# A change to a kernel

A Trainium2 kernel in Tile for eight cores. Each change is traced through the code before it is run; then its result is given, and at the end why.

## The inputs

From the reference program:

~~~python
kernel_name = 'mk_vit_tower_d1_tok_img768_r4_f9647e'
~~~

The reference program's inputs, by name, type and shape, before any split over the cores:

~~~text
x: bfloat16 [16, 3, 96, 96]
L0_tok_conv_w: bfloat16 [192, 3, 16, 16]
L0_tok_conv_b: bfloat16 [192]
L0_tok_pos_table: bfloat16 [1024, 192]
L0_attn_norm1_w: bfloat16 [192]
L0_attn_in_proj_W: bfloat16 [192, 1025]
L0_attn_conv_w: bfloat16 [640, 4]
L0_attn_conv_b: bfloat16 [640]
L0_attn_dt_bias: bfloat16 [1]
L0_attn_A_log: bfloat16 [1]
L0_attn_D: bfloat16 [1]
L0_attn_ssm_norm_w: bfloat16 [384]
L0_attn_out_proj_W: bfloat16 [384, 192]
L0_attn_norm2_w: bfloat16 [192]
L0_attn_mlp_W1: bfloat16 [192, 768]
L0_attn_mlp_W2: bfloat16 [768, 192]
L0_ffn_Wg: bfloat16 [192, 8]
L0_ffn_W1: bfloat16 [8, 192, 384]
L0_ffn_b1: bfloat16 [8, 384]
L0_ffn_W2: bfloat16 [8, 384, 192]
L0_ffn_b2: bfloat16 [8, 192]
~~~

## The kernel

This version passes the check below.

~~~python
import numpy as np
import concourse.bass as bass
from concourse import mybir
BF = mybir.dt.bfloat16
F32 = mybir.dt.float32
AF = mybir.ActivationFunctionType
OP = mybir.AluOpType
ET = mybir.EngineType
U = 76
G1 = 40
EPS = 1e-5
def input_shard_spec():
    return {"x": (("core_a", "core_b", "hbm"), None, None, None)}
def _consts():
    repa = np.zeros((128, U), np.float32)
    repb = np.zeros((128, U), np.float32)
    eq = np.zeros((128, U), np.float32)
    for im in range(2):
        o = im * G1
        for a in range(36):
            ph, pw = a // 6, a % 6
            (repb if pw >= 3 else repa)[(36 if ph >= 3 else 0) + a, o + a] = 1.0
            repa[72, o + a] = 1.0
            eq[o + a, o + a] = 1.0
    return np.concatenate([repa, repb, eq], axis=1)
def kernel(tc, ins, outs):
    nc = tc.nc
    V, S, P, PE, Y = nc.vector, nc.scalar, nc.gpsimd, nc.tensor, nc.sync
    import ml_dtypes
    cst_d = nc.inline_tensor(_consts().astype(ml_dtypes.bfloat16), name="cst_tab")
    NC = 3 * U
    with tc.sbuf_pool(name="sb", bufs=1) as sb, tc.psum_pool(name="ps", bufs=1) as ps, \
            tc.manual_schedule(engines={ET.PE, ET.Activation, ET.SP, ET.DVE, ET.Pool}):
        def st(shape, dt=BF, name=None):
            return sb.tile(shape, dt, name=name)
        def pt(shape, tag, dt=F32):
            return ps.tile(shape, dt, name=tag, tag=tag)
        def im2(ap):
            return ap.rearrange("p ... (b l) -> p ... b l", b=2)
        S.preload_act_table_set("natural_log_exp_and_others")
        cst = st([128, NC], name="cst")
        xs = st([112, 16 * U], name="xs")
        cw = st([96, 2, 768], name="cw")
        posb = st([73, 384], name="posb")
        wi = st([96, 2, 1025], name="wi")
        wd = st([96, 2], name="wd")
        cwk = st([128, 5, 4], name="cwk")
        cb = st([1, 640], name="cb")
        sc = st([U, 3], name="sc")
        n1 = st([96, 2], name="n1")
        n2 = st([96, 2], name="n2")
        nw = st([128, 3], name="nw")
        wo = st([128, 3, 192], name="wo")
        w1 = st([96, 2, 768], name="w1")
        w2 = st([128, 6, 192], name="w2")
        wg = st([96, 2, 8], name="wg")
        ew1 = st([97, 8, 2, 384], name="ew1")
        ew2 = st([128, 8, 3, 192], name="ew2")
        eb2 = st([8, 192], name="eb2")
        z0 = st([128, 512], name="z0")
        ones = st([128, 128], name="ones")
        V.memset(z0[:], 0.0)
        V.memset(ones[:], 1.0)
        V.memset(xs[0:32, 576:16 * G1], 0.0)
        V.memset(xs[32:64, :], 0.0)
        x = ins["x"]
        cwd = ins["L0_tok_conv_w"][:, :, :, :].rearrange("(a p) c i j -> p a (c i j)", p=96)
        pos = ins["L0_tok_pos_table"][:, :]
        def loadx(q, c, b):
            q.dma_start(out=xs[c * 16:(c + 1) * 16, b * 16 * G1:b * 16 * G1 + 576].rearrange("p (h w) -> p h w", h=6),
                        in_=x[b, c, :, :].rearrange("(ph i) w -> i ph w", i=16))
        Y.dma_start(out=cw[:, 0, :], in_=cwd[:, 0, :])
        Y.dma_start(out=cw[:, 1, :], in_=cwd[:, 1, :])
        for c in (1, 2):
            for b in range(2):
                loadx(Y, c, b)
        Y.dma_start(out=wd[:], in_=ins["L0_attn_in_proj_W"][:, 1024:1025].rearrange("(p c) n -> p (c n)", c=2))
        Y.dma_start(out=n1[:], in_=ins["L0_attn_norm1_w"][:].rearrange("(p c) -> p c", c=2))
        Y.dma_start(out=posb[72:73, 0:192], in_=ins["L0_tok_conv_b"][:].unsqueeze(0))
        Y.dma_start(out=cst[:], in_=cst_d[:, :])
        Y.dma_start(out=sc[:, 0:1], in_=ins["L0_attn_A_log"][:].unsqueeze(0).to_broadcast([U, 1]))
        Y.dma_start(out=sc[:, 2:3], in_=ins["L0_attn_dt_bias"][:].unsqueeze(0).to_broadcast([U, 1]))
        Y.dma_start(out=wi[:], in_=ins["L0_attn_in_proj_W"][:, :].rearrange("(p c) n -> p c n", c=2))
        Y.dma_start(out=cb[:], in_=ins["L0_attn_conv_b"][:].unsqueeze(0))
        Y.dma_start(out=sc[:, 1:2], in_=ins["L0_attn_D"][:].unsqueeze(0).to_broadcast([U, 1]))
        Y.dma_start(out=wo[:], in_=ins["L0_attn_out_proj_W"][:, :].rearrange("(c p) n -> p c n", c=3))
        Y.dma_start(out=nw[:], in_=ins["L0_attn_ssm_norm_w"][:].rearrange("(c p) -> p c", c=3))
        Y.dma_start(out=n2[:], in_=ins["L0_attn_norm2_w"][:].rearrange("(p c) -> p c", c=2))
        Y.dma_start(out=w1[:], in_=ins["L0_attn_mlp_W1"][:, :].rearrange("(p c) n -> p c n", c=2))
        Y.dma_start(out=w2[:], in_=ins["L0_attn_mlp_W2"][:, :].rearrange("(p c) n -> p c n", c=6))
        Y.dma_start(out=wg[:], in_=ins["L0_ffn_Wg"][:, :].rearrange("(p c) n -> p c n", c=2))
        Y.dma_start(out=eb2[:], in_=ins["L0_ffn_b2"][:, :])
        Y.dma_start(out=ew1[96:97, :, 0, :], in_=ins["L0_ffn_b1"][:, :].unsqueeze(0))
        for h in range(2):
            es = slice(4 * h, 4 * h + 4)
            Y.dma_start(out=ew1[0:96, es, :, :], in_=ins["L0_ffn_W1"][es, :, :].rearrange("e (p c) n -> p e c n", c=2))
        for h in range(2):
            es = slice(4 * h, 4 * h + 4)
            Y.dma_start(out=ew2[:, es, :, :], in_=ins["L0_ffn_W2"][es, :, :].rearrange("e (p c) n -> p e c n", c=3))
        loadx(P, 0, 0)
        loadx(P, 0, 1)
        ident = st([128, 128], name="ident")
        P.affine_select(ident[:], ones[:], [[-1, 128]], OP.is_equal, 0.0, base=0, channel_multiplier=1)
        idU = ident[0:U, 0:U]
        P.dma_start(out=cwk[:], in_=ins["L0_attn_conv_w"][:, :].rearrange("(q p) k -> p q k", p=128))
        for o in range(2):
            P.dma_start(out=posb[36 * o:36 * o + 36, :],
                        in_=bass.AP(pos.tensor, o * 32 * 192, [[160 * 192, 6], [5 * 192, 6], [1, 384]]))
        repA = cst[0:73, 0:U]
        repB = cst[0:72, U:2 * U]
        eq = cst[0:U, 2 * U:3 * U]
        bW = pt([128, 512], "bW")
        def warm(n, cols=128):
            for _ in range(n):
                PE.matmul(bW[:, 0:cols], z0[:, 0:128], z0[:, 0:cols], start=True, stop=True, skip_group_check=True)
        mh = st([U, 1], F32, name="mh")
        V.memset(mh[:], -0.5)
        ee = st([U, 1], F32, name="ee")
        V.memset(ee[:], float(np.e))
        epc = st([U, 1], F32, name="epc")
        V.memset(epc[:], EPS)
        ep2 = st([U, 1], F32, name="ep2")
        V.memset(ep2[:], EPS * EPS)
        onf = st([U, 96], F32, name="onf")
        V.memset(onf[:], 1.0)
        xr = st([128, 5, U + 3], name="xr")
        V.memset(xr[:, :, 0:3], 0.0)
        hg = st([128, 8, 3, U], name="hg")
        V.memset(hg[:, :, :, 36:G1], 0.0)
        xF = st([97, 2, U], name="xF")
        V.memset(xF[96:97, :, :], 1.0)
        def pow_rs(a, name):
            r = st([U, 1], F32, name=name)
            P.tensor_tensor(r[:], a, mh[:], OP.pow)
            return r
        def rstd(v, name, scale=1.0, eps=None):
            lv = st([U, 1], F32, name=name + "l")
            S.activation(lv[:], v, AF.Ln, scale=scale, bias=(epc if eps is None else eps)[:, 0:1])
            r = st([U, 1], F32, name=name)
            S.activation(r[:], lv[:], AF.Exp, scale=-0.5)
            return r
        dg = st([128, 5, 4, 128], name="dg")
        cwf = st([128, 5, 4], F32, name="cwf")
        def mkdg(eng, q, ks=range(4)):
            for k in ks:
                if eng is S:
                    S.activation(dg[:, q, k, :], ident[:], AF.Copy, scale=cwf[:, q, k:k + 1])
                else:
                    V.tensor_scalar(dg[:, q, k, :], ident[:], cwk[:, q, k:k + 1], None, OP.mult)
        pws = [pt([128, 8, 96], f"b{h}", BF) for h in range(3)]
        for h in range(3):
            PE.matmul(pws[h][:].rearrange("p j o -> p (j o)").bitcast(F32), z0[:, 0:128], z0[:, 0:384], start=True, stop=True)
        warm(2, 512)
        warm(1)
        wT = st([112, 8, 192], name="wT")
        for a in range(2):
            for j in range(8):
                for u in range(2):
                    bank = pws[0] if a == 0 else pws[1 + j // 4]
                    PE.transpose(bank[u * 64:u * 64 + 48, j, :], cw[:, a, u * 8 + j:768:16], ident[0:96, 0:96])
        warm(5)
        V.tensor_copy(wT[:, :, 0:96], pws[0][0:112, :, :])
        V.tensor_copy(xs[64:112, 0:16 * U - 8], xs[0:48, 8:16 * U])
        V.tensor_copy(cwf[:], cwk[:])
        mkdg(V, 3)
        mkdg(V, 4)
        mkdg(V, 1, range(2))
        S.copy(wT[:, 0:4, 96:192], pws[1][0:112, 0:4, :])
        S.copy(wT[:, 4:8, 96:192], pws[2][0:112, 4:8, :])
        def pdg(q, k):
            P.tensor_scalar(dg[:, q, k, :], ident[:], cwf[:, q, k:k + 1], 1.0, OP.mult, OP.mult)
        scf = st([U, 3], F32, name="scf")
        wdn = st([96, 2], F32, name="wdn")
        P.tensor_tensor(wdn[:], wd[:], n1[:], OP.mult)
        P.tensor_copy(scf[:, 0:1], sc[:, 0:1])
        aexp = st([U, 1], F32, name="aexp")
        P.tensor_tensor(aexp[:], ee[:], scf[:, 0:1], OP.pow)
        nae = st([U, 1], F32, name="nae")
        P.tensor_scalar(nae[:], aexp[:], -1.0, 0.0, OP.mult, OP.add)
        idf = st([U, U], F32, name="idf")
        P.tensor_copy(idf[:], idU)
        P.tensor_copy(scf[:, 2:3], sc[:, 2:3])
        for q_, k_ in ((1, 2), (1, 3), (2, 0)):
            pdg(q_, k_)
        dwd = st([96, 2, 96], name="dwd")
        pwB = pt([U, 2, 96], "b3")
        wB = st([U, 192], name="wB")
        H = pt([U, 192], "bH")
        for i, j in enumerate((0, 1, 2, 3, 4, 5, 6, 7)):
            PE.matmul(H[:], xs[:, j:16 * U:16], wT[:, j, :], start=(i == 0), stop=False)
        PE.matmul(H[:], repB, posb[0:72, 192:384], start=False, stop=False)
        PE.matmul(H[:], repA, posb[0:73, 0:192], start=False, stop=True)
        for c in range(2):
            S.activation(dwd[:, c, :], ident[0:96, 0:96], AF.Copy, scale=wdn[:, c:c + 1])
        mkdg(S, 0, range(0, 3))
        for c in range(2):
            PE.matmul(pwB[:, c, :], ones[0:96, 0:U], dwd[:, c, :], start=True, stop=True)
        S.copy(wB[:].rearrange("t (p c) -> t c p", c=2), pwB[:])
        mkdg(S, 0, range(3, 4))
        warm(8)
        st1 = st([U, 6], F32, name="st1")
        mv1 = st([U, 2], F32, name="mv1")
        V.bn_stats(st1[:], H[:])
        V.bn_aggr(mv1[:], st1[:])
        Hc = st([U, 192], F32, name="Hc")
        S.copy(Hc[:], H[:])
        r2 = rstd(mv1[:, 1:2], "r2", 1.0 + EPS, ep2)
        dm1 = st([U, U], F32, name="dm1")
        P.tensor_scalar(dm1[:], idU, mv1[:, 0:1], -1.0, OP.mult, OP.mult)
        junk0 = st([U, 192], name="junk0")
        sdt = st([U, 1], F32, name="sdt")
        V.scalar_tensor_tensor(junk0[:], Hc[:], mv1[:, 0:1], wB[:], OP.subtract, OP.mult, accum_out=sdt[:])
        d2 = st([U, U], name="d2")
        V.tensor_scalar(d2[:], idU, r2[:, 0:1], None, OP.mult)
        pT = pt([96, 2, U], "b0")
        Hcv = Hc[:].rearrange("t (p c) -> t c p", c=2)
        for c in range(2):
            PE.matmul(pT[:, c, :], Hcv[:, c, :], idf[:], start=(c == 0), stop=False, skip_group_check=True)
        warm(3)
        for c in range(2):
            PE.matmul(pT[:, c, :], onf[:, 0:96], dm1[:], start=False, stop=(c == 1), skip_group_check=True)
        hF = st([96, 2, U], name="hF")
        V.tensor_tensor(hF[:], pT[:], n1[:].unsqueeze(2).to_broadcast([96, 2, U]), OP.mult)
        xep = st([U, 1], F32, name="xep")
        S.activation(xep[:], sdt[:], AF.Exp, scale=r2[:, 0:1], bias=scf[:, 2:3])
        p1 = st([U, 1], F32, name="p1")
        V.tensor_scalar(p1[:], xep[:], 1e38, 1.0, OP.min, OP.add)
        xln = st([U, 1], F32, name="xln")
        S.activation(xln[:], p1[:], AF.Ln)
        xdt = st([U, 1], F32, name="xdt")
        V.tensor_scalar(xdt[:], sdt[:], r2[:, 0:1], scf[:, 2:3], OP.mult, OP.add)
        av = st([U, 1], F32, name="av")
        pdg(2, 1)
        P.tensor_tensor(av[:], p1[:], nae[:], OP.pow)
        dtc = st([U, 1], F32, name="dtc")
        S.preload_act_table_set("silu_and_others")
        pr = pt([128, 5, U], "b2")
        pR2 = pt([128, U], "b1")
        PE.matmul(pR2[:], ones[0:U, 0:128], d2[:], start=True, stop=True)
        warm(3)
        for q in (3, 4):
            for c in range(2):
                PE.matmul(pr[:, q, :], wi[:, c, 384 + q * 128:512 + q * 128], hF[:, c, :], start=(c == 0), stop=(c == 1))
        for q in (0, 1, 2):
            for c in range(2):
                PE.matmul(pr[:, q, :], wi[:, c, 384 + q * 128:512 + q * 128], hF[:, c, :], start=(c == 0), stop=(c == 1))
        pz = pt([128, 3, U], "b3")
        for c3 in range(3):
            for c in range(2):
                PE.matmul(pz[:, c3, :], wi[:, c, c3 * 128:c3 * 128 + 128], hF[:, c, :], start=(c == 0), stop=(c == 1))
        pBC = pt([128, 2, U], "b4")
        for q in range(2):
            PE.matmul(pBC[:, q, :], cb[0:1, 384 + q * 128:512 + q * 128], ones[0:1, 0:U], start=(q == 0), stop=False, skip_group_check=True)
        pX = [None] * 3
        pX[0] = pt([U, 128], "b5")
        PE.matmul(pX[0][:], ones[0:1, 0:U], cb[0:1, 0:128], start=True, stop=False)
        r2B = st([128, U], F32, name="r2B")
        V.tensor_copy(r2B[:], pR2[:])
        V.tensor_tensor(dtc[:], xdt[:], xln[:], OP.max)
        dav = st([U, U], F32, name="dav")
        P.tensor_scalar(dav[:], eq, av[:, 0:1], 1.0, OP.mult, OP.mult)
        ddt = st([U, U], F32, name="ddt")
        P.tensor_scalar(ddt[:], eq, dtc[:, 0:1], 1.0, OP.mult, OP.mult)
        def rb(n):
            return r2B[:].unsqueeze(1).to_broadcast([128, n, U])
        V.tensor_tensor(xr[:, 3:5, 3:], pr[:, 3:5, :], rb(2), OP.mult)
        V.tensor_tensor(xr[:, 0:3, 3:], pr[:, 0:3, :], rb(3), OP.mult)
        mkdg(V, 2, range(2, 4))
        for q in range(2):
            for k in range(4):
                PE.matmul(pBC[:, q, :], dg[:, 3 + q, k, :], xr[:, 3 + q, k:k + U], start=False, stop=(q == 1 and k == 3), skip_group_check=True)
        P.tensor_copy(scf[:, 1:2], sc[:, 1:2])
        dI = st([U, U], name="dI")
        P.tensor_scalar(dI[:], eq, scf[:, 1:2], 1.0, OP.mult, OP.mult)
        sB = st([128, 2, U], name="sB")
        S.activation(sB[:], pBC[:], AF.Silu)
        paB = pt([U, U], "b1")
        for q in range(3):
            if q:
                pX[q] = pt([U, 128], ("b0", "b2")[q - 1])
                PE.matmul(pX[q][:], ones[0:1, 0:U], cb[0:1, q * 128:(q + 1) * 128], start=True, stop=False)
            if q == 2:
                pG = pt([U, U], "b4")
                PE.matmul(pG[:], sB[:, 0, :], sB[:, 1, :], start=True, stop=True)
            for k in range(4):
                PE.matmul(pX[q][:], xr[:, q, k:k + U], dg[:, q, k, :], start=False, stop=(k == 3))
            if q == 0:
                PE.matmul(paB[:], onf[:, 0:U], dav[:], start=True, stop=True)
        zt = st([128, 3, U], name="zt")
        V.tensor_tensor(zt[:], pz[:], rb(3), OP.mult)
        Q = st([U, U], F32, name="Q")
        V.tensor_tensor_scan(Q[:], paB[:], ddt[:], 0.0, OP.mult, OP.add)
        M = st([U, U], name="M")
        V.tensor_tensor(M[:], pG[:], Q[:], OP.mult)
        py = pt([128, 3, U], "b1")
        sX = st([U, 384], name="sX")
        sZ = st([128, 3, U], name="sZ")
        for c in range(3):
            if c == 1:
                S.activation(sZ[:], zt[:], AF.Silu)
            S.activation(sX[:, c * 128:c * 128 + 128], pX[c][:], AF.Silu)
        S.preload_act_table_set("natural_log_exp_and_others")
        warm(4)
        for c in range(3):
            PE.matmul(py[:, c, :], sX[:, c * 128:c * 128 + 128], dI[:], start=True, stop=False)
            PE.matmul(py[:, c, :], sX[:, c * 128:c * 128 + 128], M[:], start=False, stop=True)
        warm(5)
        g = st([128, 3, U], name="g")
        V.tensor_tensor(g[:], py[:], sZ[:], OP.mult)
        sq = st([128, 3, U], name="sq")
        V.tensor_tensor(sq[:], g[:], g[:], OP.mult)
        nwf = st([128, 3], F32, name="nwf")
        P.tensor_copy(nwf[:], nw[:])
        wop = st([128, 3, 192], name="wop")
        for c in range(3):
            P.tensor_scalar(wop[:, c, :], wo[:, c, :], nwf[:, c:c + 1], 1.0, OP.mult, OP.mult)
        a1 = st([U, 1], F32, name="a1")
        P.tensor_scalar(a1[:], mv1[:, 1:2], 1.0, EPS, OP.mult, OP.add)
        r1 = pow_rs(a1[:], "r1")
        iot = st([U, 8], F32, name="iot")
        P.iota(iot[:], [[1, 8]], base=0, channel_multiplier=0, allow_small_or_imprecise_dtypes=True)
        u = st([U, 192], name="u")
        V.tensor_scalar(u[:], Hc[:], mv1[:, 0:1], r1[:, 0:1], OP.subtract, OP.mult)
        pmo = pt([U, 192], "b3")
        pss = pt([U, 1], "b5")
        for c in range(3):
            if c == 2:
                for k in range(3):
                    PE.matmul(pss[:], sq[:, k, :], ones[:, 0:1], start=(k == 0), stop=(k == 2))
            PE.matmul(pmo[:], g[:, c, :], wop[:, c, :], start=(c == 0), stop=(c == 2))
        wgs = pt([96, 8], "b0")
        for c in range(2):
            PE.matmul(wgs[:], ones[0:96, 0:96], wg[:, c, :], start=(c == 0), stop=(c == 1))
        warm(11)
        r3 = rstd(pss[:], "r3", 1.0 / 384)
        v = st([U, 192], name="v")
        V.scalar_tensor_tensor(v[:], pmo[:], r3[:, 0:1], u[:], OP.mult, OP.add)
        junk = st([U, 192], name="junk")
        svv = st([U, 1], F32, name="svv")
        S.activation(junk[:], v[:], AF.Square, scale=float(192 ** -0.5), accum_out=svv[:])
        r4 = rstd(svv[:], "r4")
        S.preload_act_table_set("gelu_and_others")
        pR = pt([96, 2, U], "b4")
        vv = v[:].rearrange("t (p c) -> t c p", c=2)
        for c in range(2):
            PE.matmul(pR[:, c, :], vv[:, c, :], idU, start=True, stop=True)
        warm(6)
        rF = st([96, 2, U], name="rF")
        V.tensor_tensor(rF[:], pR[:], n2[:].unsqueeze(2).to_broadcast([96, 2, U]), OP.mult)
        d4 = st([U, U], name="d4")
        V.tensor_scalar(d4[:], idU, r4[:, 0:1], None, OP.mult)
        wgc = st([96, 2, 8], F32, name="wgc")
        for c in range(2):
            V.scalar_tensor_tensor(wgc[:, c, :], wgs[:], -1.0 / 192, wg[:, c, :], OP.mult, OP.add)
        gm = st([128, 6, U], name="gm")
        pms = []
        pR4 = pt([128, U], "b2")
        for h in range(2):
            pm = pt([128, 3, U], f"b{5 - 5 * h}")
            pms.append(pm)
            for k in range(3):
                c6 = 3 * h + k
                for c in range(2):
                    PE.matmul(pm[:, k, :], w1[:, c, c6:768:6], rF[:, c, :], start=(c == 0), stop=(c == 1))
            if h == 0:
                PE.matmul(pR4[:], ones[0:U, 0:128], d4[:], start=True, stop=True)
        r4B = st([128, U], F32, name="r4B")
        V.tensor_copy(r4B[:], pR4[:])
        pmr = st([128, 6, U], name="pmr")
        for h in range(2):
            V.tensor_tensor(pmr[:, 3 * h:3 * h + 3, :], pms[h][:], r4B[:].unsqueeze(1).to_broadcast([128, 3, U]), OP.mult)
            S.activation(gm[:, 3 * h:3 * h + 3, :], pmr[:, 3 * h:3 * h + 3, :], AF.Gelu)
        S.preload_act_table_set("natural_log_exp_and_others")
        warm(10)
        for c6 in range(6):
            PE.matmul(H[:], gm[:, c6, :], w2[:, c6, :], start=False, stop=(c6 == 5), skip_group_check=True)
        st2 = st([U, 6], F32, name="st2")
        mv2 = st([U, 2], F32, name="mv2")
        half = st([8, 8, 128], name="half")
        P.memset(half[:], 0.5)
        sel = st([8, 8, 128], name="sel")
        P.affine_select(sel[:], half[:], [[-1, 8], [0, 128]], OP.is_equal, 0.0, base=0, channel_multiplier=1)
        eb2h = st([8, 192], name="eb2h")
        P.tensor_scalar(eb2h[:], eb2[:], 0.5, 1.0, OP.mult, OP.mult)
        V.bn_stats(st2[:], H[:])
        h32 = st([U, 192], F32, name="h32")
        V.tensor_copy(h32[:], H[:])
        V.bn_aggr(mv2[:], st2[:])
        r5 = rstd(mv2[:, 1:2], "r5")
        S.preload_act_table_set("gelu_and_others")
        ph32 = pt([96, 2, U], "b2")
        h32v = h32[:].rearrange("t (p c) -> t c p", c=2)
        warm(8)
        for c in range(2):
            PE.transpose(ph32[:, c, :], h32v[:, c, :], idf[:])
        hc2 = st([U, 192], name="hc2")
        V.tensor_scalar(hc2[:], h32[:], mv2[:, 0:1], None, OP.subtract)
        d5 = st([U, U], name="d5")
        V.tensor_scalar(d5[:], idU, r5[:, 0:1], None, OP.mult)
        hT = st([96, 2, U], F32, name="hT")
        V.tensor_copy(hT[:], ph32[:])
        pL = pt([96, 2, U], "b4")
        hc2v = hc2[:].rearrange("t (p c) -> t c p", c=2)
        warm(8)
        for c in range(2):
            PE.matmul(pL[:, c, :], hc2v[:, c, :], d5[:], start=True, stop=True)
        V.tensor_copy(xF[0:96, :, :], pL[:])
        r5h = st([U, 1], F32, name="r5h")
        V.tensor_scalar(r5h[:], r5[:], 0.5, None, OP.mult)
        pg = pt([U, 8], "b3")
        for c in range(2):
            PE.matmul(pg[:], hT[:, c, :], wgc[:, c, :], start=(c == 0), stop=(c == 1))
        warm(3)
        m8 = st([U, 8], F32, name="m8")
        V.max(m8[:], pg[:])
        dm = st([U, 2], F32, name="dm")
        V.tensor_tensor(dm[:], m8[:, 0:2], bass.AP(m8[:].tensor, m8[:].offset + 1, [m8[:].ap[0], [-1, 2]]), OP.subtract)
        i8 = st([U, 8], mybir.dt.uint32, name="i8")
        V.max_index(i8[:], m8[:], pg[:])
        msk = st([U, 2, 8], F32, name="msk")
        V.tensor_tensor(msk[:], iot[:].unsqueeze(1).to_broadcast([U, 2, 8]), i8[:, 0:2].unsqueeze(2).to_broadcast([U, 2, 8]), OP.is_equal)
        thg = st([U, 2], F32, name="thg")
        S.activation(thg[:], dm[:], AF.Tanh, scale=r5h[:, 0:1])
        gw = st([U, 2, 8], name="gw")
        V.scalar_tensor_tensor(gw[:], thg[:].unsqueeze(2).to_broadcast([U, 2, 8]), 1.0, msk[:], OP.add, OP.mult)
        he = st([128, 8, 3, 2, 36], name="he")
        gT = st([8, U], name="gT")
        def real(ap):
            return bass.AP(ap.tensor, ap.offset, [*ap.ap[:-1], [G1, 2], [1, 36]])
        def up(q):
            ph = pt([128, 2, 3, 72], ("b5", "b0", "b1", "bW")[q])
            for e2_ in range(2):
                e = 2 * q + e2_
                for c3 in range(3):
                    PE.matmul(ph[:, e2_, c3, :], ew1[0:97, e, 0, c3:384:3], real(xF[0:97, 0, :]), start=True, stop=False)
                    PE.matmul(ph[:, e2_, c3, :], ew1[0:96, e, 1, c3:384:3], real(xF[0:96, 1, :]), start=False, stop=True)
            S.activation(he[:, 2 * q:2 * q + 2, :, :, :], ph[:].rearrange("p e c (b l) -> p e c b l", b=2), AF.Gelu)
        pBs = []
        up(0)
        up(1)
        pgT = pt([8, U], "b3")
        for k in range(2):
            PE.matmul(pgT[:], gw[:, k, :], idU, start=(k == 0), stop=(k == 1))
        V.tensor_copy(gT[:], pgT[:])
        up(2)
        for h in range(2):
            pB = pt([128, 4, 2, 36], ("b2", "b4")[h])
            pBs.append(pB)
            for e in range(4):
                PE.matmul(pB[:, e, :, :], sel[:, 4 * h + e, :], real(gT[:, :]), start=True, stop=True)
            if h == 0:
                up(3)
        PE.matmul(H[:], gT[:], eb2h[:], start=False, stop=False, skip_group_check=True)
        for e in range(8):
            V.tensor_tensor(real(hg[:, e, :, :]), he[:, e, :, :, :], pBs[e // 4][:, e % 4, :, :].unsqueeze(1).to_broadcast([128, 3, 2, 36]), OP.mult)
            for c3 in range(3):
                PE.matmul(H[:], hg[:, e, c3, :], ew2[:, e, c3, :], start=False, stop=(e == 7 and c3 == 2), skip_group_check=True)
        mine = st([U, 192], name="mine")
        V.tensor_copy(mine[:], H[:])
        every = st([U // 2, 8, 384], name="every")
        with tc.collective(replica_groups=[list(range(8))], shared_outs=[every[:]], sems=1) as cc:
            (recv,) = cc.sems
            cc.remote_dma_broadcast_einops(every[:], mine[:], remote_sem=recv, repeat="R (q two) f -> S q R (two f)", sizes={"two": 2})
            cc.wait_inc(recv, 16, acquire=[every[:]])
        for b, q in ((0, Y), (1, Y)):
            q.dma_start(out=outs[0][b:16:2, :, :].rearrange("r (q two) d -> q r (two d)", two=2),
                        in_=every[G1 // 2 * b:G1 // 2 * b + 18, :, :])
~~~

## The check

Each version is built for the chip and then run in the instruction-level simulator with its race detector on. The run must end, and the outputs must be finite and agree with the reference within bounds. A version can fail by a data race, a semaphore race, a deadlock, NaN or inf, wrong values, a read of memory that it has not written, or a refusal by the build. The simulator fills memory that was never written with NaN and refuses most reads of bytes that still belong to an earlier tile. Tile gives a tile its slot at its first write; tiles of one tag take their slots in the order in which the code first writes them, while other ready work may be reordered; a deadlock over slots is found when the kernel is built.

## Change 1, to the kernel above

~~~diff
--- before.py
+++ after.py
@@ -102,7 +102,7 @@
         ident = st([128, 128], name="ident")
         P.affine_select(ident[:], ones[:], [[-1, 128]], OP.is_equal, 0.0, base=0, channel_multiplier=1)
         idU = ident[0:U, 0:U]
-        P.dma_start(out=cwk[:], in_=ins["L0_attn_conv_w"][:, :].rearrange("(q p) k -> p q k", p=128))
+        S.dma_start(out=cwk[:], in_=ins["L0_attn_conv_w"][:, :].rearrange("(q p) k -> p q k", p=128))
         for o in range(2):
             P.dma_start(out=posb[36 * o:36 * o + 36, :],
                         in_=bass.AP(pos.tensor, o * 32 * 192, [[160 * 192, 6], [5 * 192, 6], [1, 384]]))
@@ -161,27 +161,27 @@
         warm(5)
         V.tensor_copy(wT[:, :, 0:96], pws[0][0:112, :, :])
         V.tensor_copy(xs[64:112, 0:16 * U - 8], xs[0:48, 8:16 * U])
-        V.tensor_copy(cwf[:], cwk[:])
+        P.tensor_copy(cwf[:], cwk[:])
         mkdg(V, 3)
         mkdg(V, 4)
-        mkdg(V, 1, range(2))
+        mkdg(V, 1)
         S.copy(wT[:, 0:4, 96:192], pws[1][0:112, 0:4, :])
         S.copy(wT[:, 4:8, 96:192], pws[2][0:112, 4:8, :])
         def pdg(q, k):
             P.tensor_scalar(dg[:, q, k, :], ident[:], cwf[:, q, k:k + 1], 1.0, OP.mult, OP.mult)
         scf = st([U, 3], F32, name="scf")
         wdn = st([96, 2], F32, name="wdn")
+        idf = st([U, U], F32, name="idf")
+        P.tensor_copy(idf[:], idU)
+        pdg(2, 0)
         P.tensor_tensor(wdn[:], wd[:], n1[:], OP.mult)
-        P.tensor_copy(scf[:, 0:1], sc[:, 0:1])
+        for k in range(1, 4):
+            pdg(2, k)
         aexp = st([U, 1], F32, name="aexp")
-        P.tensor_tensor(aexp[:], ee[:], scf[:, 0:1], OP.pow)
         nae = st([U, 1], F32, name="nae")
         P.tensor_scalar(nae[:], aexp[:], -1.0, 0.0, OP.mult, OP.add)
-        idf = st([U, U], F32, name="idf")
-        P.tensor_copy(idf[:], idU)
         P.tensor_copy(scf[:, 2:3], sc[:, 2:3])
-        for q_, k_ in ((1, 2), (1, 3), (2, 0)):
-            pdg(q_, k_)
+        mkdg(S, 0, range(2))
         dwd = st([96, 2, 96], name="dwd")
         pwB = pt([U, 2, 96], "b3")
         wB = st([U, 192], name="wB")
@@ -192,11 +192,11 @@
         PE.matmul(H[:], repA, posb[0:73, 0:192], start=False, stop=True)
         for c in range(2):
             S.activation(dwd[:, c, :], ident[0:96, 0:96], AF.Copy, scale=wdn[:, c:c + 1])
-        mkdg(S, 0, range(0, 3))
+        mkdg(S, 0, range(2, 4))
+        S.activation(aexp[:], sc[:, 0:1], AF.Exp)
         for c in range(2):
             PE.matmul(pwB[:, c, :], ones[0:96, 0:U], dwd[:, c, :], start=True, stop=True)
         S.copy(wB[:].rearrange("t (p c) -> t c p", c=2), pwB[:])
-        mkdg(S, 0, range(3, 4))
         warm(8)
         st1 = st([U, 6], F32, name="st1")
         mv1 = st([U, 2], F32, name="mv1")
@@ -230,7 +230,6 @@
         xdt = st([U, 1], F32, name="xdt")
         V.tensor_scalar(xdt[:], sdt[:], r2[:, 0:1], scf[:, 2:3], OP.mult, OP.add)
         av = st([U, 1], F32, name="av")
-        pdg(2, 1)
         P.tensor_tensor(av[:], p1[:], nae[:], OP.pow)
         dtc = st([U, 1], F32, name="dtc")
         S.preload_act_table_set("silu_and_others")
@@ -265,7 +264,6 @@
             return r2B[:].unsqueeze(1).to_broadcast([128, n, U])
         V.tensor_tensor(xr[:, 3:5, 3:], pr[:, 3:5, :], rb(2), OP.mult)
         V.tensor_tensor(xr[:, 0:3, 3:], pr[:, 0:3, :], rb(3), OP.mult)
-        mkdg(V, 2, range(2, 4))
         for q in range(2):
             for k in range(4):
                 PE.matmul(pBC[:, q, :], dg[:, 3 + q, k, :], xr[:, 3 + q, k:k + U], start=False, stop=(q == 1 and k == 3), skip_group_check=True)
~~~

### Trace

1. The diff, hunk by hunk.
 - The `cwk` load moves from the Pool queue to the Activation queue.
 - The copy `cwf <- cwk` moves from `V` to `P`.
 - `mkdg(V, 1, range(2))` becomes `mkdg(V, 1)`, so k = 0..3 of q = 1.
 - On Pool, `idf` is now written first, then `pdg(2, 0)`, `wdn`, and `pdg(2, 1..3)`. The copy into `scf[:, 0:1]` and the `pow` that wrote `aexp` are removed, and so is the loop over (1,2), (1,3), (2,0). `nae` and `scf[:, 2:3]` stay.
 - `mkdg(S, 0, range(2))` is added before `dwd`.
 - After `dwd`, `mkdg(S, 0, range(2, 4))` replaces `range(0, 3)`, and `S.activation(aexp[:], sc[:, 0:1], AF.Exp)` is added. The later `mkdg(S, 0, range(3, 4))` is removed.
 - `pdg(2, 1)` before `av` is removed, and so is `mkdg(V, 2, range(2, 4))`.
 - No PSUM tag, pool or shape changes.

2. The moved load: `S.dma_start(out=cwk[:], ...)`. It follows `S.preload_act_table_set("natural_log_exp_and_others")` on Activation. The Trainium skill, on its DMA page, lists SP and Activation as the issuers of hardware-generated DMAs, and this copy neither casts nor accumulates, so the issuer is legal. The readers of `cwk` are the `V` products for q = 3, 4, 1 and the new `P.tensor_copy(cwf[:], cwk[:])`. All are written after the load, and Tile makes the semaphores. This closes.

3. The new Pool copy `P.tensor_copy(cwf[:], cwk[:])`: bf16 to F32, SBUF to SBUF, 20 elements per partition. Pool may not touch PSUM, and neither side is PSUM. The readers of `cwf` are `pdg` on Pool and the `S` branch of `mkdg`, both later in the text. The `V` branch reads `cwk`, not `cwf`, so moving the copy off `V` takes nothing from it.

4. Is every slice of `dg` (q 0..4, k 0..3) written before the matmuls read it?
 - q = 3 and q = 4: `mkdg(V, 3)` and `mkdg(V, 4)`, k = 0..3.
 - q = 1: `mkdg(V, 1)`, k = 0..3. This replaces two on `V` and (1,2), (1,3) on Pool.
 - q = 2: `pdg(2, 0)`, then `pdg(2, 1)`, `pdg(2, 2)`, `pdg(2, 3)`. This replaces (2,0), (2,1) on Pool and 2, 3 on `V`.
 - q = 0: `mkdg(S, 0, range(2))` gives 0, 1; `range(2, 4)` gives 2, 3.
 That makes 20 slices, each written once. The first read, `dg[:, 3 + q, k, :]` for `pBC`, comes far later. This closes.

5. Could the new Activation order form a cycle with Pool? Activation runs two `S.copy` into `wT`, `dg[0, 0..1]`, the two `dwd`, `dg[0, 2..3]`, the `Exp`, then the copy into `wB`. The `dwd` instructions need `wdn`, which Pool writes after `cwf`, `idf` and `dg[2, 0]`. None of those needs an Activation result except the `cwk` load, which was issued at the top of the Activation queue. No cycle appears up to `wdn`.

6. The removed scalar: `P.tensor_copy(scf[:, 0:1], sc[:, 0:1])`. The reads of `scf` that remain are `scf[:, 2:3]` in `xep` and `xdt`, and `scf[:, 1:2]` in `dI`; each still has its copy. Column 0 has no reader left. `ee` loses its only reader, which harms nothing.

7. Is the new `Exp` legal? Input `sc[:, 0:1]` is bf16 [76, 1] in SBUF, output `aexp` is F32 [76, 1] in SBUF. The active set was preloaded as `natural_log_exp_and_others`; the skill's ScalarE page says that set holds exp and ln. The value is the exponential of `A_log`, as the `pow` of e gave. The instruction itself is sound.

8. Who writes `aexp` before its first read? The lines after the change, in order, are:
 `aexp = st([U, 1], F32, name="aexp")`
 `nae = st([U, 1], F32, name="nae")`
 `P.tensor_scalar(nae[:], aexp[:], -1.0, 0.0, OP.mult, OP.add)`
 and then, after `scf[:, 2:3]`, `mkdg(S, 0, range(2))`, the `H` matmuls, `dwd` and `mkdg(S, 0, range(2, 4))`:
 `S.activation(aexp[:], sc[:, 0:1], AF.Exp)`.
 The removed line `P.tensor_tensor(aexp[:], ee[:], scf[:, 0:1], OP.pow)` was the only writer ahead of the read, and `st` writes nothing.

9. Could dependency tracking make the Pool read wait for the later `Exp`? Tile tracks read-after-write from the history of accesses as instructions are traced. When `nae` is traced, the history of `aexp` is empty, so no wait on a writer is made. The later `Exp` becomes a write after a read: it must follow `nae`, the opposite of what the value needs. The text order thus fixes the fault on every schedule, and no race is open, because the read is ordered ahead of the write.

10. What would the read return? The pool has `bufs=1` and `aexp` has its own name, so no earlier tile of that tag supplies data. A tile gets its slot at its first write, and there has been none. The 76 values read were never written as `aexp`. Were the read let through with NaN fill, `nae` would be NaN, `av` from `pow(p1, nae)` would be NaN, and `dav`, `paB`, the scan `Q` and the output would follow. The invalid read comes before all of that.

11. Remaining places. `idf` is written on Pool after `ident` on the same engine and before the `pT` matmuls. Dropping `pdg(2, 1)` leaves `av` reading `p1` and `nae`, with no lost producer other than the one in step 8. Dropping `mkdg(V, 2, range(2, 4))` is covered by step 4.

12. Weighing. The `dg` redistribution, the moved load and the Activation order all close. One fault stands, certain on every schedule: `P.tensor_scalar(nae[:], aexp[:], ...)` precedes the only write of `aexp`. The forecast is a read of memory never written, met at `nae`, ahead of any NaN further along.

Verdict before the run: it reads memory that it has not written, or goes out of bounds (chance of passing: 3 in 100).

### Result

The version read memory that it had not written, or went out of bounds.

~~~text
concourse.bass_interp.WorkerFailure: Worker process crashed during simulation: 1 (exit code 1), 2 (exit code 1), 3 (exit code 1), 4 (exit code 1), 5 (exit code 1), 6 (exit code 1), 7 (exit code 1), 8 (exit code 1)
Worker 1 raised RuntimeError: Attempt to read data for sbuf tensor aexp_254 (id: 42) accessed memory that's uninitialized
(The other workers' errors are in this exception's `raised`, and on stderr.)
~~~

## Trying a fix

Step 8 found this fault: the message names `aexp_254`, which `P.tensor_scalar(nae[:], aexp[:], ...)` reads before its only write, the `Exp`. Moving that Pool line behind the `Exp` supplies the write and keeps the new Activation order.

~~~diff
--- before.py
+++ after.py
@@ -180,5 +180,4 @@
         aexp = st([U, 1], F32, name="aexp")
         nae = st([U, 1], F32, name="nae")
-        P.tensor_scalar(nae[:], aexp[:], -1.0, 0.0, OP.mult, OP.add)
         P.tensor_copy(scf[:, 2:3], sc[:, 2:3])
         mkdg(S, 0, range(2))
@@ -195,4 +194,5 @@
         mkdg(S, 0, range(2, 4))
         S.activation(aexp[:], sc[:, 0:1], AF.Exp)
+        P.tensor_scalar(nae[:], aexp[:], -1.0, 0.0, OP.mult, OP.add)
         for c in range(2):
             PE.matmul(pwB[:, c, :], ones[0:96, 0:U], dwd[:, c, :], start=True, stop=True)
~~~

The `Exp` now writes `aexp` before Pool reads it, and `nae` still precedes the `pow` into `av`. Pool gains a wait on Activation; the `Exp` needs only `sc` and the Activation work before it, whose Pool inputs `wdn`, `cwf` and `ident` come earlier on Pool, so no cycle forms. The remaining risk is a hidden second fault or the table-based `Exp` shifting values slightly; both look small. Chance of passing: 93 in 100.

The patched version passed the check.

The pass confirms the moved `nae` line together with the rest of the change; the patched version was not run on a chip, and no hunk was tested alone. The patch cures the fault. Pool's `nae`, and the Pool work after it, now stands behind the `Exp` and the Activation work ahead of that. Writing the `Exp` above the old `nae` line would be another place to mend it.

## Why change 1 failed

Tile's dependencies follow the access history in the order in which the code is written, so in straight-line code a read does not wait for a write of its tile written below it. Before the change, the `pow` on Pool stood above the `nae` line and supplied `aexp`. With the patch the pair is a read after a write, with a wait.

A chip would be harmed too: `nae` would take whatever bytes lie in that SBUF slot, and `av`, `dav`, `paB` and `Q` would carry them into the output (not run).

The trace in hindsight. The forecast was right. Steps 8 and 9 decided it, and both hold: the reader stands above the writer, and the written order fixes this on every schedule. The refusal came at the read, as step 10 expected. The patched version keeps the moved load, the Pool copy of `cwf` and the `dg` split, so its pass agrees with steps 2 to 6 for the whole version as far as the simulator goes, without proving each hunk alone.

To carry over. When a change moves or replaces the write of a tile, on the same engine or another, check that every reader that needs the value still stands below the new write in the code, since Tile derives waits from the written order.
